# A change to a kernel

A Trainium2 kernel in Tile for eight cores. Each change is traced through the code before it is run; then its result is given, and at the end why.

## The inputs

From the reference program:

~~~python
kernel_name = 'mk_prb_d1_jaxref_r8_197b30'
_drawn_inputs = setup_float32
def setup_float32(seed: int=0):
    np.random.seed(seed)
    _w = jnp.asarray
    def _L0_attn_setup():
        import jax, jax.numpy as jnp
        import numpy as np
        import math
        HIDDEN = 128
        HEADS = 16
        HEAD_DIM = HIDDEN // HEADS
        key = jax.random.key(0)
        ks = jax.random.split(key, 7)
        B, S = (2, 256)
        scale = 1.0 / math.sqrt(HIDDEN)
        return {'x': jax.random.normal(ks[0], (B, S, HIDDEN), dtype=jnp.float32), 'Wq': jax.random.normal(ks[1], (HIDDEN, HIDDEN), dtype=jnp.float32) * scale, 'Wk': jax.random.normal(ks[2], (HIDDEN, HIDDEN), dtype=jnp.float32) * scale, 'Wv': jax.random.normal(ks[3], (HIDDEN, HIDDEN), dtype=jnp.float32) * scale, 'Wo': jax.random.normal(ks[4], (HIDDEN, HIDDEN), dtype=jnp.float32) * scale, 'quantum_phase': jax.random.normal(ks[5], (HEADS, HEAD_DIM), dtype=jnp.float32), 'quantum_amplitude': jnp.ones((HEADS, HEAD_DIM), dtype=jnp.float32)}
    _L0_attn_in = _L0_attn_setup()
    def _L0_ffn_setup():
        import jax, jax.numpy as jnp
        import numpy as np
        TOP_K = 2
        key = jax.random.key(0)
        k1, k2, k3, k4 = jax.random.split(key, 4)
        B, S, H, F, E = (2, 256, 128, 352, 8)
        hidden_states = jax.random.normal(k1, (B, S, H), dtype=jnp.float32)
        wqkv = jax.random.normal(k2, (3 * E, H), dtype=jnp.float32) * 0.02
        w1 = jax.random.normal(k3, (E, 2 * F, H), dtype=jnp.float32) * 0.02
        w2 = jax.random.normal(k4, (E, H, F), dtype=jnp.float32) * 0.02
        return {'hidden_states': hidden_states, 'wqkv': wqkv, 'w1': w1, 'w2': w2}
    _L0_ffn_in = _L0_ffn_setup()
    _d = {'L0_attn_x': _L0_attn_in['x'], 'L0_attn_Wq': _L0_attn_in['Wq'], 'L0_attn_Wk': _L0_attn_in['Wk'], 'L0_attn_Wv': _L0_attn_in['Wv'], 'L0_attn_Wo': _L0_attn_in['Wo'], 'L0_attn_quantum_phase': _L0_attn_in['quantum_phase'], 'L0_attn_quantum_amplitude': _L0_attn_in['quantum_amplitude'], 'L0_ffn_wqkv': _L0_ffn_in['wqkv'], 'L0_ffn_w1': _L0_ffn_in['w1'], 'L0_ffn_w2': _L0_ffn_in['w2']}
    _x0 = _d['L0_attn_x']
    _d['L0_attn_x'] = jax.random.normal(jax.random.fold_in(jax.random.key(0), 1), (1, 2048, 128), dtype=_x0.dtype)
    del _x0
    return _d
def setup_float32(seed=0):
    import zlib
    import numpy as np
    out = dict(_drawn_inputs(seed))
    spreads = {'L0_attn_quantum_amplitude': (1.0, 0.6)}
    factors = {'L0_attn_Wq': 3.564,
     'L0_attn_Wk': 3.18,
     'L0_attn_quantum_phase': 3.175,
     'L0_ffn_wqkv': 8.0,
     'L0_ffn_w1': 8.0,
     'L0_ffn_w2': 8.0}
    for name, (base, spread) in spreads.items():
        noise = np.random.default_rng([zlib.crc32(name.encode()), seed]).standard_normal(out[name].shape)
        drawn = base * np.exp(spread * noise) if base else spread * noise
        out[name] = jnp.asarray(drawn.astype(out[name].dtype))
    for name, factor in factors.items():
        out[name] = (out[name] * factor).astype(out[name].dtype)
    return out
def setup_inputs():
    return {k: jnp.asarray(v).astype(jnp.bfloat16) for k, v in setup_float32(0).items()}
~~~

## The kernel

This version passes the check below. Lines that stand in the diff are not repeated here, as marked.

~~~python
import contextlib
import math
import numpy as np
import ml_dtypes
import concourse.bass as bass
import concourse.tile as tile
from concourse import mybir
F32 = mybir.dt.float32
F16 = mybir.dt.float16
BF = mybir.dt.bfloat16
I32 = mybir.dt.int32
OP = mybir.AluOpType
AF = mybir.ActivationFunctionType
AX = mybir.AxisListType
CORES = ("core_a", "core_b", "hbm")
# ... lines 16 to 22 stand in the diff
        "L0_attn_Wq": (None, CORES),
        "L0_attn_Wk": (None, CORES),
        "L0_attn_Wv": (None, CORES),
        "L0_attn_quantum_phase": (CORES, None),
        "L0_attn_quantum_amplitude": (CORES, None),
# ... lines 28 to 34 stand in the diff
    shape[axis] = n
    return a.to_broadcast(shape)
def kernel(tc: tile.TileContext, ins: dict, outs: list) -> None:
    nc = tc.nc
    x = ins["L0_attn_x"]
    out = outs[0]
    w1, w2, wqkv = ins["L0_ffn_w1"], ins["L0_ffn_w2"], ins["L0_ffn_wqkv"]
    Wo = ins["L0_attn_Wo"]
    tok = (np.arange(128)[:, None] * T + np.arange(T)[None, :]).astype(np.float64)
    ang = 2 * np.pi * tok / S
    sel_np = np.zeros((128, 18))
    for g in range(4):
        for d in range(9):
            sel_np[32 * g + d, 9 * (g % 2) + d] = 1.0
    tri_np = np.broadcast_to(np.tril(np.ones((8, 8)), -1).reshape(1, 64), (128, 64))
    c32_np = np.concatenate([np.cos(ang), np.sin(ang), np.eye(128), sel_np, tri_np], 1).astype(np.float32)
# ... lines 51 to 56 stand in the diff
    d32 = nc.inline_tensor(c32_np, name="c_f32")
    d16 = nc.inline_tensor(c16_np, name="c_b16")
    ET = mybir.EngineType
    with contextlib.ExitStack() as es:
        P = es.enter_context(tc.sbuf_pool(name="main", bufs=1))
        WK = es.enter_context(tc.sbuf_pool(name="work", bufs=2))
        PS = es.enter_context(tc.psum_pool(name="psS", bufs=2))
        PA = es.enter_context(tc.psum_pool(name="psA", bufs=1))
        PM = es.enter_context(tc.psum_pool(name="psM", bufs=3))
# ... lines 66 to 198 stand in the diff
            for j in range(4):
# ... lines 200 to 276 stand in the diff
        mx = P.tile([128, 2, 24], F32, name="mx")
        pe = P.tile([128, 2, 8, 8], F32, name="pe")
        pm = P.tile([128, 2, 8], F32, name="pm")
        den = P.tile([128, 2, 8], F32, name="den")
        lg = P.tile([128, 2, 8], F32, name="lg")
        rk = P.tile([128, 2, 8, 8], F32, name="rk")
        rq = P.tile([128, 2, 8, 8], F32, name="rq")
        mk = P.tile([128, 2, 8], F32, name="mk")
        top = P.tile([128, 2], F32, name="top")
# ... lines 286 to 294 stand in the diff
                nc.tensor.transpose(pt[:, t, :], xno[:, t, :], idf)
            nc.vector.tensor_copy(xT32[:], pt[:])
            nc.vector.tensor_copy(xTb[:], xT32[:].rearrange("p t c -> p (t c)"))
            pt = misc([128, 24], BF)
            nc.tensor.transpose(pt[:], wr[:], idb[0:24, 0:24])
            nc.vector.tensor_copy(wrT[:], pt[:])
        def router1():
            pr = misc([128, 2, 24], F32)
            for t in range(2):
                nc.tensor.matmul(pr[:, t, :], lhsT=xT32[:, t, :], rhs=wrT[:], start=True, stop=True)
            nc.vector.tensor_copy(mx[:], pr[:])
            nc.vector.tensor_tensor(pe[:], bc(mx[:, :, 0:8], 3, 8), bc(mx[:, :, 8:16], 2, 8), OP.mult)
            nc.vector.tensor_reduce(pm[:], pe[:], AX.X, OP.max)
            nc.vector.tensor_tensor(pe[:], pe[:], bc(pm[:], 3, 8), OP.subtract)
        def router2():
            nc.scalar.activation(pe[:], pe[:], AF.Exp)
        def router3():
            nc.vector.tensor_reduce(den[:], pe[:], AX.X, OP.add)
            nc.vector.reciprocal(den[:], den[:])
            nc.vector.tensor_tensor(pe[:], pe[:], bc(den[:], 3, 8), OP.mult)
            nc.vector.tensor_tensor(pe[:], pe[:], bc(mx[:, :, 16:24], 2, 8), OP.mult)
            nc.vector.tensor_reduce(lg[:], pe[:], AX.X, OP.add)
            nc.vector.tensor_tensor(rk[:], bc(lg[:], 2, 8), bc(lg[:], 3, 8), OP.is_equal)
            nc.vector.tensor_tensor(rk[:], rk[:], bc(tri, 1, 2), OP.mult)
            nc.vector.tensor_tensor(rq[:], bc(lg[:], 2, 8), bc(lg[:], 3, 8), OP.is_gt)
            nc.vector.tensor_tensor(rk[:], rk[:], rq[:], OP.add)
            nc.vector.tensor_reduce(mk[:], rk[:], AX.X, OP.add)
            nc.vector.tensor_scalar(mk[:], mk[:], 2.0, None, OP.is_lt)
            nc.vector.tensor_reduce(top[:], lg[:], AX.X, OP.max)
            nc.vector.tensor_tensor(lg[:], lg[:], bc(top[:], 2, 8), OP.subtract)
        def router4():
            nc.scalar.activation(lg[:], lg[:], AF.Exp)
        def router5():
            nc.vector.tensor_tensor(lg[:], lg[:], mk[:], OP.mult)
            nc.vector.tensor_reduce(cden[:], lg[:], AX.X, OP.add)
            nc.vector.reciprocal(cden[:], cden[:])
            nc.vector.scalar_tensor_tensor(cw[:], lg[:], 0.5, bc(cden[:], 2, 8), OP.mult, OP.mult)
        base = P.tile([128, T, 128], BF, name="base")
        evy = P.tile([128, 8, 2, 128], BF, name="evy")
        ysend = P.tile([128, 2, 128], BF, name="ysend")
        yacc = P.tile([128, 2, 128], F32, name="yacc")
# ... lines 336 to 381 stand in the diff
                else:
                    dst = ysend if e == 7 else yacc
# ... lines 384 to 528 stand in the diff
~~~

## The check

Each version is built for the chip and then run in the instruction-level simulator with its race detector on. The run must end, and the outputs must be finite and agree with the reference within bounds. A version can fail by a data race, a semaphore race, a deadlock, NaN or inf, wrong values, a read of memory that it has not written, or a refusal by the build. The simulator fills memory that was never written with NaN and refuses most reads of bytes that still belong to an earlier tile. Tile gives a tile its slot at its first write; tiles of one tag take their slots in the order in which the code first writes them, while other ready work may be reordered; a deadlock over slots is found when the kernel is built.

## Change 1, to the kernel above

~~~diff
--- before.py
+++ after.py
@@ -16,7 +16,7 @@
 ALL = [list(range(8))]
 S = 2048
 T = 16
-OFF = 60.0
+OFF = 64.0
 MS = 64.0
 def input_shard_spec():
     return {
@@ -28,7 +28,7 @@
         "L0_ffn_w1": (CORES, None, None),
         "L0_ffn_w2": (CORES, None, None),
     }
-BLOCKS = [(0, 2), (2, 4), (6, 4), (10, 4), (14, 2)]
+NB, NP = 8, 8
 def bc(ap, axis, n):
     a = ap.unsqueeze(axis)
     shape = list(a.shape)
@@ -51,6 +51,7 @@
     sh = np.zeros((128, 128))
     sh[(np.arange(128) + 1) % 128, np.arange(128)] = 1.0
     c16_np = np.concatenate([
+        np.eye(128).astype(ml_dtypes.bfloat16).view(np.uint16),
         (np.eye(128) - 1.0 / 128).astype(ml_dtypes.bfloat16).view(np.uint16),
         np.eye(128).astype(np.float16).view(np.uint16),
         sh.astype(np.float16).view(np.uint16)], 1).view(ml_dtypes.bfloat16)
@@ -66,133 +67,144 @@
         es.enter_context(tc.manual_schedule(engines={ET.PE, ET.Activation, ET.DVE, ET.SP}))
         def misc(shape, dt):
             return PM.tile(shape, dt, name="m", tag="m")
-        xs = P.tile([128, T, 128], BF, name="xs")
+        xs = P.tile([128, T + 2, 128], BF, name="xs")
         xv = x.rearrange("o (p t) h -> (o p) t h", t=T)
+        ph = P.tile([128, 16], BF, name="ph")
+        am = P.tile([128, 16], BF, name="am")
+        c16 = P.tile([128, 512], BF, name="c16")
+        c32 = P.tile([128, 242], F32, name="c32")
+        wn = P.tile([128, 3, 16], BF, name="wn")
+        nc.scalar.dma_start(out=ph[:], in_=ins["L0_attn_quantum_phase"].rearrange("h d -> (h d)").partition_broadcast(128))
+        nc.scalar.dma_start(out=c16[:], in_=d16[:])
+        nc.scalar.dma_start(out=am[:], in_=ins["L0_attn_quantum_amplitude"].rearrange("h d -> (h d)").partition_broadcast(128))
         for q in range(4):
             nc.sync.dma_start(out=xs[:, 4 * q:4 * q + 4, :], in_=xv[:, 4 * q:4 * q + 4, :])
-        ph = P.tile([128, 16], BF, name="ph")
-        nc.gpsimd.dma_start(out=ph[:], in_=ins["L0_attn_quantum_phase"].rearrange("h d -> (h d)").partition_broadcast(128))
-        am = P.tile([128, 16], BF, name="am")
-        nc.gpsimd.dma_start(out=am[:], in_=ins["L0_attn_quantum_amplitude"].rearrange("h d -> (h d)").partition_broadcast(128))
-        wn = P.tile([128, 3, 16], BF, name="wn")
         for i, n in enumerate(("q", "k", "v")):
             nc.gpsimd.dma_start(out=wn[:, i, :], in_=ins["L0_attn_W" + n][:, :])
-        c16 = P.tile([128, 384], BF, name="c16")
-        nc.sync.dma_start(out=c16[:], in_=d16[:])
-        c32 = P.tile([128, 242], F32, name="c32")
+        pid = nc.sync.partition_id()
+        nc.sync.dma_start(out=xs[:, T:T + 2, :], in_=xv[:, bass.ds(pid * 2, 2), :])
+        xo = xs[:, T:T + 2, :]
         nc.sync.dma_start(out=c32[:], in_=d32[:])
-        w1n = P.tile([128, 6, 128], BF, name="w1n")
+        w1n = P.tile([88, 8, 128], BF, name="w1n")
         w2n = P.tile([128, 352], BF, name="w2n")
-        for half in range(2):
-            r0 = 352 * half
-            nc.sync.dma_start(out=w1n[:, 3 * half:3 * half + 2, :], in_=w1[0, r0:r0 + 256, :].rearrange("(c p) h -> p c h", p=128))
-            nc.sync.dma_start(out=w1n[0:96, 3 * half + 2, :], in_=w1[0, r0 + 256:r0 + 352, :])
+        nc.sync.dma_start(out=w1n[:], in_=w1[0, :, :].rearrange("(c p) h -> p c h", p=88))
         nc.sync.dma_start(out=w2n[:], in_=w2[0, :, :])
         wr = P.tile([24, 128], BF, name="wr")
         nc.sync.dma_start(out=wr[:], in_=wqkv[:, :])
-        pid = nc.sync.partition_id()
-        xo = P.tile([128, 2, 128], BF, name="xo")
-        nc.sync.dma_start(out=xo[:], in_=xv[:, bass.ds(pid * 2, 2), :])
-        wo = P.tile([16, 8, 128], BF, name="wo")
-        nc.sync.dma_start(out=wo[:], in_=Wo.rearrange("(r p) c -> p r c", p=16))
-        cmat, idh, shm = c16[:, 0:128], c16[:, 128:256].bitcast(F16), c16[:, 256:384].bitcast(F16)
+        wo = P.tile([128, 128], BF, name="wo")
+        nc.sync.dma_start(out=wo[:], in_=Wo[:, :])
+        idb, cmat, idh, shm = c16[:, 0:128], c16[:, 128:256], c16[:, 256:384].bitcast(F16), c16[:, 384:512].bitcast(F16)
         cs = c32[:, 0:32].rearrange("p (a t) -> p a t", a=2)
         idf, sel, tri = c32[:, 32:160], c32[:, 160:178], c32[:, 178:242].rearrange("p (a b) -> p a b", a=8)
-        idb_t = P.tile([128, 128], BF, name="idb")
-        idb = idb_t[:]
-        nc.gpsimd.memset(idb, 1.0)
-        nc.gpsimd.affine_select(out=idb, in_=idb, compare_op=OP.is_equal, fill=0.0, base=0, pattern=[[-1, 128]], channel_multiplier=1)
         KN = P.tile([128, T, 2, 32], F16, name="KN")
-        QN = P.tile([128, T, 2, 32], F16, name="QN")
+        QN = P.tile([128, T, 2, 2, 32], F16, name="QN")
         V = P.tile([128, T, 2, 32], F16, name="V")
         KS = P.tile([128, 2, 2, 32], F16, name="KS")
         WS = P.tile([128, 1088], BF, name="WS")
-        flat = lambda t: t[:].rearrange("p t h d -> p (t h d)").bitcast(mybir.dt.uint32)
+        U32 = mybir.dt.uint32
+        flat = lambda t: t[:].rearrange("p t h d -> p (t h d)").bitcast(U32)
         nc.vector.memset(flat(KN), 0)
-        nc.vector.memset(flat(QN), 0)
-        nc.vector.memset(flat(KS), 0)
+        nc.vector.memset(QN[:].rearrange("p t r h d -> p (t r h d)").bitcast(U32), 0)
+        nc.vector.memset(KS[:].rearrange("p r h d -> p (r h d)").bitcast(U32), 0)
         nc.vector.memset(KN[:, :, :, 0:1], MS)
-        eps = P.tile([128, 1], F32, name="eps")
-        nc.vector.memset(eps[:], 1e-5)
         nc.gpsimd.memset(flat(V), 0)
         nc.gpsimd.memset(V[:, :, :, 8:9], 1.0)
         nc.gpsimd.memset(WS[96:128, 960:1088], 0.0)
         nc.scalar.preload_act_table(AF.Sin)
+        mo = P.tile([128, 4, 16], F32, name="mo")
+        RND = 1.5 * 2.0 ** 23
+        nc.vector.tensor_scalar(mo[:, 0, :], ph[:], 1.0 / (2 * math.pi), 0.25, OP.mult, OP.add)
+        nc.vector.tensor_scalar(mo[:, 1, :], mo[:, 0, :], RND, -RND, OP.add, OP.add)
+        nc.vector.tensor_tensor(mo[:, 2, :], mo[:, 0, :], mo[:, 1, :], OP.subtract)
+        nc.scalar.activation(mo[:, 3, :], mo[:, 2, :], AF.Sin, scale=6.283185)
         xT = P.tile([128, T, 128], BF, name="xT")
-        st = P.tile([128, T, 6], F32, name="st")
-        def xq(q):
+        st = P.tile([128, T + 2, 6], F32, name="st")
+        def xq(q, eng):
             pt = misc([128, 4, 128], BF)
             for t in range(4):
                 nc.tensor.transpose(pt[:, t, :], xs[:, 4 * q + t, :], idb)
-            nc.scalar.copy(xT[:, 4 * q:4 * q + 4, :], pt[:])
-            for t in range(4 * q, 4 * q + 4):
+            eng(xT[:, 4 * q:4 * q + 4, :], pt[:])
+        def stats(t0, t1):
+            for t in range(t0, t1):
                 nc.vector.bn_stats(st[:, t, :], xs[:, t, :])
-        xq(0)
-        xq(1)
-        mo = P.tile([128, 4, 16], F32, name="mo")
-        mi = P.tile([128, 16], I32, name="mi")
-        nc.vector.tensor_scalar(mo[:, 0, :], ph[:], math.pi / 2, None, OP.add)
-        nc.vector.tensor_scalar(mi[:], mo[:, 0, :], 1.0 / (2 * math.pi), None, OP.mult)
-        nc.vector.tensor_copy(mo[:, 1, :], mi[:])
-        nc.vector.scalar_tensor_tensor(mo[:, 2, :], mo[:, 1, :], -2 * math.pi, mo[:, 0, :], OP.mult, OP.add)
-        nc.vector.tensor_scalar(mo[:, 2, :], mo[:, 2, :], 3.1415925, -3.1415925, OP.min, OP.max)
-        nc.scalar.activation(mo[:, 3, :], mo[:, 2, :], AF.Sin)
-        psw = misc([128, 3, 16], F32)
-        nc.tensor.matmul(psw[:].rearrange("p a b -> p (a b)"), lhsT=cmat, rhs=wn[:].rearrange("p a b -> p (a b)"), start=True, stop=True)
-        xq(2)
+        nc.scalar.preload_act_table(AF.Sqrt)
+        xq(0, nc.scalar.copy)
+        stats(0, 4)
+        xq(1, nc.scalar.copy)
+        stats(4, 8)
         mod2 = P.tile([128, 2, 16], F32, name="mod2")
         nc.vector.scalar_tensor_tensor(mod2[:, 0, :], mo[:, 3, :], 8.0 ** -0.25, am[:], OP.mult, OP.mult)
         nc.vector.scalar_tensor_tensor(mod2[:, 1, :], mo[:, 3, :], 2.0 ** -0.5, am[:], OP.mult, OP.mult)
+        xq(2, nc.scalar.copy)
+        psw = misc([128, 3, 16], F32)
+        nc.tensor.matmul(psw[:].rearrange("p a b -> p (a b)"), lhsT=cmat, rhs=wn[:].rearrange("p a b -> p (a b)"), start=True, stop=True)
         wc = P.tile([128, 48], F16, name="wc")
         nc.vector.tensor_tensor(wc[:, 0:32].rearrange("p (a b) -> p a b", a=2), psw[:, 0:2, :], bc(mod2[:, 0, :], 1, 2), OP.mult)
         nc.vector.tensor_tensor(wc[:, 32:48], psw[:, 2, :], mod2[:, 1, :], OP.mult)
-        xq(3)
-        so = P.tile([128, 2, 6], F32, name="so")
-        mvo = P.tile([128, 2, 2], F32, name="mvo")
-        ro = P.tile([128, 2], F32, name="ro")
-        def own_stats():
-            for t in range(2):
-                nc.vector.bn_stats(so[:, t, :], xo[:, t, :])
-                nc.vector.bn_aggr(mvo[:, t, :], so[:, t, :])
+        xq(3, nc.scalar.copy)
+        stats(8, 18)
+        wt = PS.tile([128, 2, 1024], BF, name="wt", tag="s")
         pj = PS.tile([128, T, 64], F32, name="pj", tag="s")
         for t in range(T):
             nc.tensor.matmul(pj[:, t, 0:48], lhsT=xT[:, t, :], rhs=wc[:], start=True, stop=True)
         kq = P.tile([128, T, 16], F32, name="kq")
         nc.scalar.activation(kq[:], pj[:, :, 16:32], AF.Square)
-        va = P.tile([128, 4, T], F32, name="va")
+        T2 = T + 2
+        va = P.tile([128, 5, T2], F32, name="va")
         nc.vector.tensor_tensor(va[:, 0, :], st[:, :, 1], st[:, :, 4], OP.subtract)
         nc.vector.tensor_tensor(va[:, 1, :], st[:, :, 2], st[:, :, 5], OP.add)
-        nc.vector.scalar_tensor_tensor(va[:, 0, :], va[:, 0, :], 0.25, va[:, 0, :], OP.mult, OP.mult)
-        nc.vector.scalar_tensor_tensor(va[:, 2, :], va[:, 1, :], 1.0 / 128, va[:, 0, :], OP.mult, OP.add)
-        rs = P.tile([128, T], F32, name="rs")
-        nc.scalar.activation(rs[:], va[:, 2, :], AF.Sqrt, bias=eps[:])
-        nc.vector.tensor_scalar(va[:, 3, :], va[:, 2, :], 1e-5, None, OP.add)
+        nc.vector.scalar_tensor_tensor(va[:, 2, :], va[:, 0, :], 0.25, va[:, 0, :], OP.mult, OP.mult)
+        nc.vector.tensor_scalar(va[:, 1, :], va[:, 1, :], 1.0 / 128, 1e-5, OP.mult, OP.add)
+        nc.vector.tensor_tensor(va[:, 3, :], va[:, 1, :], va[:, 2, :], OP.add)
+        nc.vector.reciprocal(va[:, 4, :], va[:, 3, :])
+        rs = P.tile([128, T2], F32, name="rs")
+        nc.scalar.activation(rs[:], va[:, 4, :], AF.Sqrt)
+        nc.scalar.preload_act_table(AF.Exp)
         n2 = P.tile([128, T, 2], F32, name="n2")
+        nm = P.tile([128, 2], F32, name="nm")
+        oh = P.tile([128, T, 2], F32, name="oh")
         nc.vector.tensor_reduce(n2[:], kq[:].rearrange("p t (h d) -> p t h d", h=2), AX.X, OP.add)
-        nc.vector.reciprocal(va[:, 3, :], va[:, 3, :])
-        nc.vector.tensor_tensor(n2[:], n2[:], bc(va[:, 3, :], 2, 2), OP.mult)
-        nc.vector.reciprocal(rs[:], rs[:])
+        nc.vector.tensor_tensor(n2[:], n2[:], bc(va[:, 4, 0:T], 2, 2), OP.mult)
+        nc.vector.tensor_reduce(nm[:], n2[:].rearrange("p t h -> p h t"), AX.X, OP.max)
+        nc.vector.tensor_tensor(oh[:], n2[:], bc(nm[:], 1, T), OP.is_equal)
         ab = P.tile([128, 2, T], F32, name="ab")
-        nc.vector.tensor_tensor(ab[:], cs, bc(rs[:], 1, 2), OP.mult)
-        own_stats()
-        nc.scalar.activation(ro[:], mvo[:, :, 1], AF.Sqrt, bias=eps[:])
-        nc.scalar.preload_act_table(AF.Exp)
-        def rot(dst, c0):
+        nc.vector.tensor_tensor(ab[:], cs, bc(rs[:, 0:T], 1, 2), OP.mult)
+        def rot(dst, c0, t0, n):
             for a in range(2):
-                nc.vector.tensor_tensor(dst[:, :, :, 1 + 8 * a:9 + 8 * a],
-                                        pj[:, :, c0:c0 + 16].rearrange("p t (h d) -> p t h d", h=2),
-                                        bc(bc(ab[:, a, :], 2, 2), 3, 8), OP.mult)
-        rot(KN, 16)
-        nm = P.tile([128, 2, 2], F32, name="nm")
-        nc.vector.tensor_reduce(nm[:], n2[:].rearrange("p (u t) h -> p u h t", u=2), AX.X, OP.max)
-        oh = P.tile([128, T, 2], F16, name="oh")
-        nc.vector.tensor_tensor(oh[:].rearrange("p (u t) h -> p u t h", u=2), n2[:].rearrange("p (u t) h -> p u t h", u=2), bc(nm[:], 2, 8), OP.is_equal)
+                nc.vector.tensor_tensor(dst[:, t0:t0 + n, :, 1 + 8 * a:9 + 8 * a],
+                                        pj[:, t0:t0 + n, c0:c0 + 16].rearrange("p t (h d) -> p t h d", h=2),
+                                        bc(bc(ab[:, a, t0:t0 + n], 2, 2), 3, 8), OP.mult)
+        def qrot(t0, n):
+            rot(QN[:, :, 0], 0, t0, n)
+            nc.vector.tensor_copy(QN[:, t0:t0 + n, 1], QN[:, t0:t0 + n, 0])
+        qrot(0, 2)
+        rot(KN, 16, 0, T)
         kp = P.tile([128, T, 2, 16], F16, name="kp")
         nc.vector.tensor_tensor(kp[:], KN[:, :, :, 1:17], bc(oh[:], 3, 16), OP.mult)
-        rot(QN, 0)
         with nc.allow_low_precision(reason="one-hot sum"):
-            for u in range(2):
-                nc.vector.tensor_reduce(KS[:, u, :, 1:17], kp[:, 8 * u:8 * u + 8].rearrange("p t h d -> p h d t"), AX.X, OP.add)
+            nc.vector.tensor_reduce(KS[:, 0, :, 1:17], kp[:].rearrange("p t h d -> p h d t"), AX.X, OP.add)
+        nc.vector.tensor_copy(KS[:, 1], KS[:, 0])
+        def qxpose(dst, t0, eng):
+            pt = misc([128, 2, 128], F16)
+            for t in range(2):
+                nc.tensor.transpose(pt[:, t, :], QN[:, t0 + t].rearrange("p r h d -> p (r h d)"), idh)
+            eng(dst, pt[:])
+        QT1 = {}
+        def qt1(b):
+            QT1[b] = WK.tile([128, 2, 128], F16, name="qt1", tag="qt1")
+            qxpose(QT1[b][:], 2 * b, nc.scalar.copy if b == 0 else nc.vector.tensor_copy)
+        qt1(0)
+        for c in range(8):
+            nc.tensor.transpose(wt[:, 0, 88 * c:88 * c + 88], w1n[:, c, :], idb[0:88, 0:88])
+        for c in range(3):
+            n = 96 if c == 2 else 128
+            nc.tensor.transpose(wt[0:n, 1, 128 * c:128 * c + 128], w2n[:, 128 * c:128 * c + n], idb)
+        WA = P.tile([128, 8, 1088], BF, name="WA")
+        def share(dst, src, pat="R p f -> S p R f"):
+            with tc.collective(replica_groups=ALL, shared_outs=[dst], sems=1) as cc:
+                (recv,) = cc.sems
+                inc = cc.remote_dma_broadcast_einops(dst, src, remote_sem=recv, repeat=pat)
+                cc.wait_inc(recv, inc, acquire=[dst])
         KT = P.tile([128, 8, 128], F16, name="KT")
         for i in range(2):
             pt = misc([128, 4, 128], F16)
@@ -200,77 +212,40 @@
                 jp = 4 * i + j
                 nc.tensor.transpose(pt[:, j, :], KN[:, 2 * jp:2 * jp + 2, :, :].rearrange("p t h d -> p (t h d)"), idh)
             nc.scalar.copy(KT[:, 4 * i:4 * i + 4, :], pt[:])
-        QR = P.tile([128, T, 2, 64], F16, name="QR")
-        def qxpose(dst, t0, n, eng):
-            for r in range(2):
-                nc.gpsimd.tensor_copy(QR[:, t0:t0 + n, r, :], QN[:, t0:t0 + n].rearrange("p t h d -> p t (h d)"))
-            pt = misc([128, n, 128], F16)
-            for t in range(n):
-                nc.tensor.transpose(pt[:, t, :], QR[:, t0 + t].rearrange("p r d -> p (r d)"), idh)
-            eng(dst, pt[:])
-        QT1 = P.tile([128, T, 128], F16, name="QT1")
-        qxpose(QT1[:, 0:2, :], 0, 2, nc.vector.tensor_copy)
-        KST = P.tile([128, 2, 128], F16, name="KST")
-        pt = misc([128, 2, 128], F16)
-        ks4 = P.tile([128, 2, 2, 64], F16, name="ks4")
-        nc.vector.tensor_copy(ks4[:], bc(KS[:].rearrange("p u h d -> p u (h d)"), 2, 2))
-        for u in range(2):
-            nc.tensor.transpose(pt[:, u, :], ks4[:, u].rearrange("p r d -> p (r d)"), idh)
+        nc.scalar.copy(WS[:, 0:704], wt[:, 0, 0:704])
+        nc.scalar.copy(WS[:, 704:960], wt[:, 1, 0:256])
+        nc.scalar.copy(WS[0:96, 960:1088], wt[0:96, 1, 256:384])
+        share(WA[:], WS[:])
+        KST = P.tile([128, 128], F16, name="KST")
+        pt = misc([128, 128], F16)
+        nc.tensor.transpose(pt[:], KS[:].rearrange("p r h d -> p (r h d)"), idh)
         nc.vector.tensor_copy(KST[:], pt[:])
-        sms = {}
-        def submax(b, g):
-            t0, n = BLOCKS[b]
-            if b not in sms:
-                sms[b] = P.tile([128, 4, 2], F32, name=f"sm{b}")
-            sm = sms[b]
-            h, par = g % 2, g // 2
-            ps = misc([128, 2, 256], F32)
-            ts = [0, 1] if n == 2 else [par, par + 2]
-            for i, t in enumerate(ts):
-                nc.tensor.matmul(ps[:, i, :], lhsT=QT1[32 * g:32 * g + 32, t0 + t, :], rhs=KST[32 * g:32 * g + 32].rearrange("p u c -> p (u c)"), start=True, stop=True)
-            nc.vector.tensor_reduce(sm[:, ts[0]:ts[1] + 1:ts[1] - ts[0], h], ps[:], AX.X, OP.max)
+        q2s = {}
+        def submax(b):
+            ps = misc([128, 2, 2, 128], F32)
+            for t in range(2):
+                for h in range(2):
+                    g = 2 * t + h
+                    nc.tensor.matmul(ps[:, t, h, :], lhsT=QT1[b][32 * g:32 * g + 32, t, :], rhs=KST[32 * g:32 * g + 32, :], start=True, stop=True)
+            sm = WK.tile([128, 2, 2], F32, name="sm", tag="sm")
+            nc.vector.tensor_reduce(sm[:], ps[:], AX.X, OP.max)
+            nc.vector.tensor_scalar(QN[:, 2 * b:2 * b + 2, :, :, 0], bc(sm[:], 2, 2), OFF, -1.0 / MS, OP.add, OP.mult)
         def q2make(b):
-            t0, n = BLOCKS[b]
-            nc.vector.tensor_scalar(QN[:, t0:t0 + n, :, 0], sms[b][:, 0:n, :], OFF, -1.0 / MS, OP.add, OP.mult)
-            q2 = WK.tile([128, 4, 128], F16, name="qt2", tag="qt2")
-            qxpose(q2[:, 0:n, :], t0, n, nc.vector.tensor_copy)
-            return q2
-        submax(0, 0)
-        submax(0, 1)
-        q2s = {0: q2make(0)}
+            q2s[b] = WK.tile([128, 2, 128], F16, name="qt2", tag="qt2")
+            qxpose(q2s[b][:], 2 * b, nc.vector.tensor_copy)
+        submax(0)
+        qrot(2, 14)
+        q2make(0)
         vr = P.tile([128, T + 1, 16], F16, name="vr")
-        nc.vector.tensor_tensor(vr[:, 0:T, :], pj[:, :, 32:48], bc(rs[:], 2, 16), OP.mult)
-        psv = misc([128, 16], F32)
-        nc.tensor.matmul(psv[:], lhsT=shm, rhs=vr[:, 0, :], start=True, stop=True)
-        def qt1_rest(q):
-            qxpose(QT1[:, q[0]:q[0] + q[1], :], q[0], q[1], nc.scalar.copy)
-        qt1_rest((2, 4))
-        nc.vector.tensor_copy(vr[:, T, :], psv[:])
-        for h in range(2):
-            nc.vector.tensor_tensor(V[:, :, h, 0:8], vr[:, 0:T, 8 * h:8 * h + 8], vr[:, 1:T + 1, 8 * h:8 * h + 8], OP.add)
-        qt1_rest((6, 4))
-        qt1_rest((10, 4))
-        qt1_rest((14, 2))
-        pt = misc([128, 704], BF)
-        for c in range(6):
-            half, cc = divmod(c, 3)
-            n = 96 if cc == 2 else 128
-            nc.tensor.transpose(pt[:, 352 * half + 128 * cc:352 * half + 128 * cc + n], w1n[0:n, c, :], idb[0:n, 0:n])
-        nc.vector.tensor_copy(WS[:, 0:704], pt[:])
-        pt = misc([128, 3, 128], BF)
-        for c in range(3):
-            n = 96 if c == 2 else 128
-            nc.tensor.transpose(pt[0:n, c, :], w2n[:, 128 * c:128 * c + n], idb)
-        nc.vector.tensor_copy(WS[:, 704:960], pt[:, 0:2, :].rearrange("p c f -> p (c f)"))
-        nc.vector.tensor_copy(WS[0:96, 960:1088], pt[0:96, 2, :])
-        WA = P.tile([128, 8, 1088], BF, name="WA")
-        def share(dst, src, pat="R p f -> S p R f"):
-            with tc.collective(replica_groups=ALL, shared_outs=[dst], sems=1) as cc:
-                (recv,) = cc.sems
-                inc = cc.remote_dma_broadcast_einops(dst, src, remote_sem=recv, repeat=pat)
-                cc.wait_inc(recv, inc, acquire=[dst])
-        share(WA[:], WS[:])
+        nc.vector.tensor_tensor(vr[:, 0:T, :], pj[:, :, 32:48], bc(rs[:, 0:T], 2, 16), OP.mult)
+        def vmake():
+            psv = misc([128, 16], F32)
+            nc.tensor.matmul(psv[:], lhsT=shm, rhs=vr[:, 0, :], start=True, stop=True)
+            nc.vector.tensor_copy(vr[:, T, :], psv[:])
+            for h in range(2):
+                nc.vector.tensor_tensor(V[:, :, h, 0:8], vr[:, 0:T, 8 * h:8 * h + 8], vr[:, 1:T + 1, 8 * h:8 * h + 8], OP.add)
         xno = P.tile([128, 2, 128], F32, name="xno")
+        mo2 = P.tile([128, 2], F32, name="mo2")
         xT32 = P.tile([128, 2, 128], F32, name="xT32")
         xTb = P.tile([128, 256], BF, name="xTb")
         wrT = P.tile([128, 24], F32, name="wrT")
@@ -286,9 +261,10 @@
         cden = P.tile([128, 2], F32, name="cden")
         cw = P.tile([128, 2, 8], F32, name="cw")
         def own_xn():
-            nc.vector.reciprocal(ro[:], ro[:])
-            for t in range(2):
-                nc.vector.tensor_scalar(xno[:, t, :], xo[:, t, :], mvo[:, t, 0:1], ro[:, t:t + 1], OP.subtract, OP.mult)
+            nc.vector.tensor_tensor(mo2[:], st[:, T:T2, 1], st[:, T:T2, 4], OP.add)
+            nc.vector.tensor_scalar(mo2[:], mo2[:], 0.5, None, OP.mult)
+            for t in range(2):
+                nc.vector.tensor_scalar(xno[:, t, :], xo[:, t, :], mo2[:, t:t + 1], rs[:, T + t:T + t + 1], OP.subtract, OP.mult)
         def own_xT():
             pt = misc([128, 2, 128], F32)
             for t in range(2):
@@ -336,46 +312,51 @@
         F = {}
         def h1(dst, e, off, n):
             nc.tensor.matmul(dst, lhsT=WA[:, e, off:off + n], rhs=xTb[:], start=True, stop=True)
-        def f_pe1(e):
+        def f_pe1a(e):
             pa = misc([128, 2, 256], F32)
             for c in range(2):
                 h1(pa[:, c, :], e, 128 * c, 128)
+            F[e] = dict(pa=pa)
+        def f_pe1b(e):
             p2 = misc([128, 2, 256], F32)
             h1(p2[0:96, 0, :], e, 256, 96)
             h1(p2[0:96, 1, :], e, 608, 96)
-            F[e] = [pa, p2]
-        def f_act(e):
-            pa, p2 = F[e][:2]
-            th = WK.tile([128, 3, 256], F32, name="th", tag="th")
-            nc.scalar.activation(th[:, 0:2, :], pa[:], AF.Tanh, scale=0.5)
-            nc.scalar.activation(th[0:96, 2, :], p2[0:96, 0, :], AF.Tanh, scale=0.5)
-            F[e].append(th)
-        def f_dve1(e):
-            pa, p2, th = F[e]
-            u = WK.tile([128, 3, 256], F32, name="u", tag="u")
-            he = WK.tile([128, 3, 256], BF, name="he", tag="he")
-            nc.vector.scalar_tensor_tensor(u[:, 0:2, :], th[:, 0:2, :], 1.0, pa[:], OP.add, OP.mult)
+            F[e]["p2"] = p2
+        def f_act1(e):
+            f = F[e]
+            f["th"] = WK.tile([128, 3, 256], F32, name="th", tag="th")
+            nc.scalar.activation(f["th"][:, 0:2, :], f["pa"][:], AF.Tanh, scale=0.5)
+        def f_act2(e):
+            f = F[e]
+            nc.scalar.activation(f["th"][0:96, 2, :], f["p2"][0:96, 0, :], AF.Tanh, scale=0.5)
+        def f_dve1a(e):
+            f = F[e]
+            f["u"] = WK.tile([128, 3, 256], F32, name="u", tag="u")
+            f["he"] = WK.tile([128, 3, 256], BF, name="he", tag="he")
+            nc.vector.scalar_tensor_tensor(f["u"][:, 0:2, :], f["th"][:, 0:2, :], 1.0, f["pa"][:], OP.add, OP.mult)
+        def f_dve1b(e):
+            f = F[e]
+            u, th, p2 = f["u"], f["th"], f["p2"]
             nc.vector.scalar_tensor_tensor(u[0:96, 2, :], th[0:96, 2, :], 1.0, p2[0:96, 0, :], OP.add, OP.mult)
-            nc.vector.tensor_tensor(he[0:96, 2, :], u[0:96, 2, :], p2[0:96, 1, :], OP.mult)
-            F[e] += [u, he]
+            nc.vector.tensor_tensor(f["he"][0:96, 2, :], u[0:96, 2, :], p2[0:96, 1, :], OP.mult)
         def f_pe2(e):
             pg = misc([128, 2, 256], F32)
             for c in range(2):
                 h1(pg[:, c, :], e, 352 + 128 * c, 128)
-            F[e].append(pg)
+            F[e]["pg"] = pg
         def f_dve2(e):
-            pa, p2, th, u, he, pg = F[e]
-            nc.vector.tensor_tensor(he[:, 0:2, :], u[:, 0:2, :], pg[:], OP.mult)
+            f = F[e]
+            nc.vector.tensor_tensor(f["he"][:, 0:2, :], f["u"][:, 0:2, :], f["pg"][:], OP.mult)
         def f_pe3(e):
-            he = F[e][4]
+            he = F[e]["he"]
             py = misc([128, 2, 128], F32)
             for t in range(2):
                 for c in range(3):
                     n = 96 if c == 2 else 128
                     nc.tensor.matmul(py[:, t, :], lhsT=he[0:n, c, 128 * t:128 * t + 128], rhs=WA[0:n, e, 704 + 128 * c:832 + 128 * c], start=(c == 0), stop=(c == 2))
-            F[e].append(py)
+            F[e]["py"] = py
         def f_dve3(e):
-            py = F[e][6]
+            py = F[e]["py"]
             for t in range(2):
                 if e == 0:
                     nc.vector.tensor_scalar(yacc[:, t, :], py[:, t, :], cw[:, t, e:e + 1], None, OP.mult)
@@ -384,145 +365,115 @@
                     nc.vector.scalar_tensor_tensor(dst[:, t, :], py[:, t, :], cw[:, t, e:e + 1], yacc[:, t, :], OP.mult, OP.add)
         def ffn_share():
             share(evy[:].rearrange("p r t c -> p r (t c)"), ysend[:].rearrange("p t c -> p (t c)"))
-            nc.gpsimd.tensor_tensor(base[:], evy[:].rearrange("p r t c -> p (r t) c"), xs[:], OP.add)
-        slots = []
-        for b, (t0, n) in enumerate(BLOCKS):
-            ns = 2 * n
-            for k in range(ns):
-                slots.append((b, k, ns))
-        NS = len(slots)
-        first = {b: i for i, (b, k, ns) in reversed(list(enumerate(slots)))}
-        pts, accs, o = {}, {}, {}
-        def scores(i, par):
-            b, k, ns = slots[i]
-            n = BLOCKS[b][1]
-            q2 = q2s[b]
-            sc = PS.tile([128, 2, 512], F32, name="sc", tag="s")
-            jps = [k] if n == 4 else [2 * k, 2 * k + 1]
-            w = 128 * n
-            for jj, jp in enumerate(jps):
-                for h in range(2):
-                    g = 2 * par + h
-                    nc.tensor.matmul(sc[:, h, jj * w:jj * w + w], lhsT=KT[32 * g:32 * g + 32, jp, :], rhs=q2[32 * g:32 * g + 32, 0:n, :].rearrange("p t c -> p (t c)"), start=True, stop=True)
+            nc.gpsimd.tensor_tensor(base[:], evy[:].rearrange("p r t c -> p (r t) c"), xs[:, 0:T, :], OP.add)
+        NS = NB * NP
+        pts, o = {}, {}
+        acc = PA.tile([128, 2, 256], F32, name="acc")
+        def scores(i):
+            b, jp = divmod(i, NP)
+            sc = PS.tile([128, 4, 256], F32, name="sc", tag="s")
+            for g in range(4):
+                nc.tensor.matmul(sc[:, g, :], lhsT=KT[32 * g:32 * g + 32, jp, :], rhs=q2s[b][32 * g:32 * g + 32].rearrange("p t c -> p (t c)"), start=True, stop=True)
             return sc
-        def expo(i, par, sc):
-            pt = WK.tile([128, 2, 512], BF, name="pt", tag="pt", bufs=8)
+        def expo(i, sc):
+            pt = WK.tile([128, 4, 256], BF, name="pt", tag="pt", bufs=5)
             nc.scalar.activation(pt[:], sc[:], AF.Exp)
-            pts[i, par] = pt
+            pts[i] = pt
         def pv(i):
-            b, k, ns = slots[i]
-            n = BLOCKS[b][1]
-            if k == 0:
-                accs[b] = PA.tile([128, 512], F32, name="acc", tag="acc")
-            acc = accs[b]
-            w = 128 * n
-            jps = [k] if n == 4 else [2 * k, 2 * k + 1]
-            for jj, jp in enumerate(jps):
-                for par in range(2):
-                    for h in range(2):
-                        g = 2 * par + h
-                        nc.tensor.matmul(acc[32 * g:32 * g + 32, 0:w], lhsT=V[:, 2 * jp + par, h, :], rhs=pts[i, par][:, h, jj * w:jj * w + w], start=(jp == 0), stop=(jp == 7))
+            b, jp = divmod(i, NP)
+            for g in range(4):
+                nc.tensor.matmul(acc[32 * g:32 * g + 32, b % 2, :], lhsT=V[:, 2 * jp + g // 2, g % 2, :], rhs=pts[i][:, g, :], start=(jp == 0), stop=(jp == NP - 1))
         def fin1(b):
-            n = BLOCKS[b][1]
-            oT = WK.tile([128, 512], F32, name="oT", tag="oT")
-            nc.vector.tensor_copy(oT[:, 0:128 * n], accs[b][:, 0:128 * n])
+            oT = WK.tile([128, 256], F32, name="oT", tag="oT")
+            nc.vector.tensor_copy(oT[:], acc[:, b % 2, :])
             o[b] = [oT]
         def fin2(b):
-            n = BLOCKS[b][1]
             oT = o[b][0]
-            nat = misc([128, 4, 2, 9], F32)
-            for t in range(n):
+            nat = misc([128, 2, 2, 9], F32)
+            for t in range(2):
                 nc.tensor.matmul(nat[:, t].rearrange("p h d -> p (h d)"), lhsT=oT[:, 128 * t:128 * t + 128], rhs=sel, start=True, stop=True)
-            rl = WK.tile([128, 4, 2], F32, name="rl", tag="rl")
-            nc.vector.reciprocal(rl[:, 0:n], nat[:, 0:n, :, 8])
-            on = WK.tile([128, 4, 2, 8], F16, name="on", tag="on")
-            nc.vector.tensor_tensor(on[:, 0:n], nat[:, 0:n, :, 0:8], bc(rl[:, 0:n], 3, 8), OP.mult)
+            rl = WK.tile([128, 2, 2], F32, name="rl", tag="rl")
+            nc.vector.reciprocal(rl[:], nat[:, :, :, 8])
+            on = WK.tile([128, 2, 2, 8], F16, name="on", tag="on")
+            nc.vector.tensor_tensor(on[:], nat[:, :, :, 0:8], bc(rl[:], 3, 8), OP.mult)
             o[b].append(on)
         def fin3(b):
-            n = BLOCKS[b][1]
             on = o[b][1]
-            po = misc([16, 4, 128], F16)
-            for t in range(n):
+            po = misc([16, 2, 128], F16)
+            for t in range(2):
                 nc.tensor.transpose(po[:, t, :], on[:, t].rearrange("p h d -> p (h d)"), idh)
-            osend = WK.tile([16, 512], F16, name="osend", tag="osend")
-            nc.vector.tensor_copy(osend[:, 0:128 * n], po[:, 0:n].rearrange("p t c -> p (t c)"))
-            ev = P.tile([16, 8, 128 * n], F16, name=f"ev{b}")
-            share(ev[:], osend[:, 0:128 * n])
+            osend = WK.tile([16, 256], F16, name="osend", tag="osend")
+            nc.vector.tensor_copy(osend[:], po[:].rearrange("p t c -> p (t c)"))
+            ev = P.tile([128, 256], F16, name=f"ev{b}")
+            share(ev[:], osend[:], "R p f -> S (R p) f")
             o[b].append(ev)
         def fin4(b):
-            t0, n = BLOCKS[b]
             ev = o[b][2]
-            pf = misc([128, 4, 128], F32)
-            for t in range(n):
-                for r in range(8):
-                    nc.tensor.matmul(pf[:, t, :], lhsT=ev[:, r, 128 * t:128 * t + 128], rhs=wo[:, r, :], start=(r == 0), stop=(r == 7))
-            ot = WK.tile([128, 4, 128], BF, name="ot", tag="ot")
-            nc.vector.tensor_tensor(ot[:, 0:n], pf[:, 0:n], base[:, t0:t0 + n, :], OP.add)
-            nc.sync.dma_start(out=out.rearrange("o (p t) h -> (o p) t h", t=T)[:, t0:t0 + n, :], in_=ot[:, 0:n])
+            pf = misc([128, 2, 128], F32)
+            for t in range(2):
+                nc.tensor.matmul(pf[:, t, :], lhsT=ev[:, 128 * t:128 * t + 128], rhs=wo[:], start=True, stop=True)
+            ot = WK.tile([128, 2, 128], BF, name="ot", tag="ot")
+            nc.vector.tensor_tensor(ot[:], pf[:], base[:, 2 * b:2 * b + 2, :], OP.add)
+            nc.sync.dma_start(out=out.rearrange("o (p t) h -> (o p) t h", t=T)[:, 2 * b:2 * b + 2, :], in_=ot[:])
+        C = {i: [] for i in range(NS + 8)}
         A = {i: [] for i in range(NS + 8)}
-        X = {i: [] for i in range(NS + 8)}
-        Y = {i: [] for i in range(NS + 8)}
+        M = {i: [] for i in range(NS + 8)}
         def at(d, i, f, *a):
             d[i].append((f, a))
-        def mkq2(b):
-            q2s[b] = q2make(b)
-        for b in range(1, 5):
-            i0 = first[b - 1]
-            ns = first[b] - i0
-            n = BLOCKS[b][1]
-            gs = [0, 1] if n == 2 else [0, 1, 2, 3]
-            if ns == 4:
-                for g in gs:
-                    at(Y, i0 + g // 2, submax, b, g)
-                at(X, i0 + 3, mkq2, b)
-            else:
-                for g in gs:
-                    at(Y, i0 + 1 + g, submax, b, g)
-                at(X, i0 + 6, mkq2, b)
-        at(Y, 1, own_xn)
-        at(Y, 2, own_xT)
-        at(X, 3, router1)
-        at(A, 4, router2)
-        at(Y, 4, router3)
-        at(A, 5, router4)
-        at(Y, 5, router5)
-        for e in range(8):
-            i = 5 + 3 * e
-            at(Y, i, f_pe1, e)
-            at(A, i + 1, f_act, e)
-            at(Y, i + 1, f_dve1, e)
-            at(Y, i + 1, f_pe2, e)
-            at(X, i + 2, f_dve2, e)
-            at(Y, i + 2, f_pe3, e)
-            at(X, i + 3, f_dve3, e)
-        at(X, 29, ffn_share)
-        for b in range(4):
-            i = first[b + 1] + 2
-            at(X, i, fin2, b)
-            at(X, i + 1, fin3, b)
-        at(Y, NS, fin4, 0)
-        at(Y, NS, fin4, 1)
-        at(Y, NS, fin4, 2)
+        for b in range(1, NB):
+            i = NP * (b - 1)
+            at(M, i + 1, qt1, b)
+            at(C, i + 3, submax, b)
+            at(M, i + 5, q2make, b)
+        at(A, 0, vmake)
+        at(A, 1, own_xn)
+        at(M, 3, own_xT)
+        at(M, 5, router1)
+        at(A, 7, router2)
+        at(A, 7, router3)
+        at(A, 9, router4)
+        at(A, 9, router5)
+        seq = [(f_pe1a, 0), (f_pe1b, 0), (f_pe2, 0)]
+        for e in range(1, 8):
+            seq += [(f_pe1a, e), (f_pe3, e - 1), (f_pe1b, e), (f_pe2, e)]
+        seq += [None, (f_pe3, 7)]
+        P0, NPR = 6, 18
+        for k, it in enumerate(seq):
+            if it is None:
+                continue
+            f, e = it
+            i = 2 * (P0 + k * NPR // len(seq)) + 1
+            at(M, i, f, e)
+            for g in {f_pe1a: [f_act1, f_dve1a], f_pe1b: [f_act2, f_dve1b], f_pe2: [f_dve2], f_pe3: [f_dve3]}[f]:
+                at(A, i + 1, g, e)
+        yl = 2 * (P0 + (len(seq) - 1) * NPR // len(seq)) + 2
+        at(A, yl, ffn_share)
+        for b in range(NB - 1):
+            at(A, NP * b + 9, fin1, b)
+            at(M, NP * b + 11, fin2, b)
+            at(M, NP * b + 13, fin3, b)
+        for b in range(6):
+            at(M, yl + 11 + 2 * b, fin4, b)
         def run(d, i):
-            for f, a in d[i]:
+            for f, a in d.get(i, []):
                 f(*a)
         for i in range(NS):
-            sc = scores(i, 0)
-            expo(i, 0, sc)
+            sc = scores(i)
+            run(C, i)
+            expo(i, sc)
             run(A, i)
-            if i >= 2:
-                pv(i - 2)
-                if slots[i - 2][1] == slots[i - 2][2] - 1:
-                    fin1(slots[i - 2][0])
-            run(X, i)
-            sc = scores(i, 1)
-            expo(i, 1, sc)
-            run(Y, i)
+            if i % 2:
+                if i >= 3:
+                    pv(i - 3)
+                    pv(i - 2)
+                run(M, i)
         pv(NS - 2)
         pv(NS - 1)
-        fin1(4)
-        fin2(4)
-        fin3(4)
-        run(Y, NS)
-        fin4(3)
-        fin4(4)
+        fin1(7)
+        fin2(7)
+        fin3(7)
+        for i in range(NS, NS + 8):
+            run(A, i)
+            run(M, i)
+        fin4(6)
+        fin4(7)
~~~

### Trace

1. The diff, hunk by hunk.
   - `OFF` 60 to 64. `BLOCKS` is replaced by `NB, NP = 8, 8`.
   - `c16_np` gains a bf16 identity, so `c16` has 512 columns.
   - Setup: `xs` gets T+2 rows (the core's own rows inside it), loads move queues, `w1n` is `[88, 8, 128]`, `wo` is `[128, 128]`, `QN` carries its duplicate, `KS` keeps one anchor key, and `wt` is a second setup tile of tag "s".
   - `qt1`, `submax` and `q2make` work per two-row block, with `sm`, `qt1` and `qt2` in the `work` pool.
   - `own_xn` takes mean and `rs` from `st`.
   - The FFN is split into finer pieces.
   - Attention loop: `sc` `[128, 4, 256]`, `pt` with bufs=5, one static `acc` `[128, 2, 256]`, and schedules `C`, `A`, `M`.

2. Constants and loads. `c16` has four 128-column slices, matched by `idb`, `cmat`, `idh`, `shm`. The scalar queue writes it before any transpose uses `idb`. `w1n` holds 8 chunks of 88 rows: 8 × 88 = 704, and the second half starts at 4 × 88 = 352, where `f_pe2` reads. `xs[:, T:T+2]` is filled by the `bass.ds(pid * 2, 2)` DMA before `stats(8, 18)` reads rows 16 and 17. `base` uses `xs[:, 0:T, :]`. These shapes close.

3. Sine argument. `ph/(2π) + 0.25`, minus its rounding by `RND`, lies in about ±0.5; scale 6.283185 gives ±π. VectorE computes in fp32 by the Trainium skill's VectorE page, so the rounding trick holds. It closes.

4. PSUM space. `wt` is 2 × 1024 × 2 = 4096 B, `pj` 16 × 64 × 4 = 4096 B, `sc` 4 × 256 × 4 = 4096 B: two banks each, two slots, four banks. `acc` is 2048 B, one bank. `PM` takes three. Total eight, so it fits.

5. Tag "s" at the start. First writes: `pj`, `wt`, `sc(0)`, `sc(1)`. `wt` is last read by the three `WS` copies; `pj` is last read by `qrot(2, 14)` and the `vr` product, all issued before `scores(0)`. No cycle appears.

6. Query and anchor. Does `qt1` see a nonzero column 0? `QN` is zeroed, `qrot` writes columns 1 to 16, and `submax(b)` writes column 0 only after `qt1(b)`: for b = 1, M(1), C(3), then `q2make` at M(5). Shapes `QN[:, 2b:2b+2, :, :, 0]` and `bc(sm[:], 2, 2)` are both `[128, 2, 2, 2]`. The shift is common to all keys of a query, so normalisation cancels it. Nothing printed shows an overflow.

7. `misc` with three slots. `seq` has 33 entries over 18 odd trips, so at most two FFN tiles per trip; k = 0, 1 fall at i = 13, and k = 32 at i = 47. Their readers run in `A` at i + 1, before the next `M`. At i = 13, `q2make` opens and closes its tile, two FFN tiles stay open, and `fin3` uses the remaining one. `submax` in `C` runs after the even trip's readers. No slot cycle is found.

8. FFN order. `f_pe2(0)` k = 2 is i = 15, `f_dve2(0)` is A(16), and `f_pe3(0)` k = 4 is i = 17. For e = 7: `f_pe2` k = 30, i = 45; `f_dve2` A(46); `f_pe3` M(47); `f_dve3` then `ffn_share` at A(48), in list order. `fin4` starts at M(59). This closes.

9. `pt` with bufs=5. On an odd trip, `expo(i)` makes i−3 to i live: four tiles. `pv(i - 3)` and `pv(i - 2)` then release two. Five slots suffice.

10. `acc` and its bits. `start=(jp == 0)` of block b clears the whole bank in quadrant g, the other half included, by the Trainium skill's PSUM page. Does that break block b−1? `pv` runs in index order, so block b−1 has issued jp = 7 before block b issues jp = 0; no later accumulation needs the cleared bits. The DVE copy of one half against PE writes to the other half is ordered by Tile's bank tracking within a tensor. That suspicion closes.

11. When does `fin1` read? The loop says `run(A, i)`, and only after it, `if i % 2:` with `pv(i - 3)` and `pv(i - 2)`. First trips: i = 3 issues pv 0, 1; i = 5 issues 2, 3; i = 7 issues 4, 5; i = 9 issues 6, 7. The schedule is `at(A, NP * b + 9, fin1, b)`, so for b = 0 it is A(9). On trip 9 the sequence is `scores(9)`, `expo(9)`, `run(A, 9)` with `router4`, `router5`, `fin1(0)`, and only then `pv(6)`, `pv(7)`. `nc.vector.tensor_copy(oT[:], acc[:, b % 2, :])` is therefore traced before the jp = 6 and jp = 7 matmuls of its own block.

12. Does anything put those matmuls first? Dependencies follow the traced accesses: the copy reads what pv 0 to 5 wrote, and pv 6 and 7 become later writers that wait for the copy. The order is enforced the wrong way round, with no race. Middle trip, b = 3: `fin1(3)` in A(33), while pv 30 and 31 are issued later on trip 33. Last, b = 6: `fin1(6)` in A(57), pv 54 and 55 afterwards. Block 7 is right: `pv(NS - 2)` and `pv(NS - 1)` precede `fin1(7)`.

13. Consequence. `oT` for blocks 0 to 6 holds sums over jp 0 to 5: 12 of the 16 key rows, numerator and denominator alike. The denominator stays positive. The late products land in `acc` and, for blocks 0 to 5, are overwritten by block b + 2's start. The PSUM page says that hardware allows a synchronised read of a partial sum. With `Wq`, `Wk` and the phase scaled up, attention is uneven, and a query whose heavy key lies in rows 12 to 15 gets a clearly different average. Seven eighths of the output rows are affected.

14. Remaining places. `fin4` multiplies `ev` `[128, 256]` by `wo` with rows 16R + p, which matches `"S (R p) f"`. `fin4` indices 59 to 69 stay within the drained range up to 71, after `fin3(5)` at 53. These close.

15. Weighing. The early `fin1` is fixed by program order on every schedule and drops a quarter of the keys for seven blocks. No race, slot cycle or build refusal was found ahead of it. The forecast is finite but wrong output.

Verdict before the run: it gives wrong values (chance of passing: 4 in 100).

### Result

The version failed with a data race.

~~~text
concourse.bass_interp.WorkerRaceCondition: Worker process crashed during simulation: 1 (exit code 1), 2 (exit code 1), 3 (exit code 1), 4 (exit code 1), 5 (exit code 1), 6 (exit code 1), 7 (exit code 1), 8 (exit code 1)
Worker 1 raised bass_rust.PsumBankConflict: PSUM bank conflict (core 0): PE WRITE(m_300) and the earlier PE WRITE(m_300) both use PSUM bank 6, partitions 0-31, and nothing orders them: the earlier instruction is PE instruction #112 and engine PE is only synchronized with PE instructions through #110. PSUM collision: two Tensor Engine matmuls from different row tiles (stationary operands at SBUF partitions 0 and 32, tiling mode 32x128) write the same PSUM bank quadrant (partitions 0-127 and 0-127) without ordering. The PE array runs different row tiles of one tiling mode concurrently; on trn2 t [cut]
Prior Instruction I-301 :  PE Matmult wait:S[Activation_88]>=9 out=[dt.float32@m_300_set:[[512, 128], [1, 128]]] in=[dt.float16@KST_296_set:[[128, 32], [1, 128]], dt.float16@qt1_258_set:[[256, 32], [1, 128]]] start_tensor_calc=True stop_tensor_calc=True tile_size=(32, 128) tile_position=(0, 0) ldweights=False  layer=timed_kernel
Current Instruction I-302 :  PE Matmult out=[dt.float32@m_300_set+128:[[512, 128], [1, 128]]] in=[dt.float16@KST_296_set+4096:[[128, 32], [1, 128]], dt.float16@qt1_258_set+8192:[[256, 32], [1, 128]]] start_tensor_calc=True stop_tensor_calc=True tile_size=(32, 128) tile_position=(32, 0) ldweights=False  layer=timed_kernel
Prior Instruction Traceback:
File "kernel.py", line 236, in kernel
submax(0)
File "kernel.py", line 229, in submax
nc.tensor.matmul(ps[:, t, h, :], lhsT=QT1[b][32 * g:32 * g + 32, t, :], rhs=KST[32 * g:32 * g + 32, :], start=True, stop=True)
~~~

## Trying a fix

The message, cut after "on trn2 t", names two TensorE writes to `m_300`, PSUM bank 6: I-301 from row tile 0, I-302 from row tile 32, with nothing ordering them. Change 1 made `ps = misc([128, 2, 2, 128], F32)`, 2048 bytes, so all four `g` of `submax` share one bank. The Trainium skill's PSUM page forbids that for different row tiles. `sc[:, g, :]` repeats the slip: `g` 0, 1 share one bank and 2, 3 the next. Here each row tile is to get its own bank. `submax` can use `h` alone, since rows 64 to 127 duplicate 0 to 63. `scores` must pair two `jp` with two `g`; four banks per `sc`, double-buffered, would not fit. The early `fin1` of steps 11 and 12 is mended too, by moving it to `M`.

~~~diff
--- before.py
+++ after.py
@@ -223,11 +223,10 @@
         q2s = {}
         def submax(b):
-            ps = misc([128, 2, 2, 128], F32)
-            for t in range(2):
-                for h in range(2):
-                    g = 2 * t + h
-                    nc.tensor.matmul(ps[:, t, h, :], lhsT=QT1[b][32 * g:32 * g + 32, t, :], rhs=KST[32 * g:32 * g + 32, :], start=True, stop=True)
             sm = WK.tile([128, 2, 2], F32, name="sm", tag="sm")
-            nc.vector.tensor_reduce(sm[:], ps[:], AX.X, OP.max)
+            for h in range(2):
+                ps = misc([128, 2, 128], F32)
+                for t in range(2):
+                    nc.tensor.matmul(ps[:, t, :], lhsT=QT1[b][32 * h:32 * h + 32, t, :], rhs=KST[32 * h:32 * h + 32, :], start=True, stop=True)
+                nc.vector.tensor_reduce(sm[:, :, h], ps[:], AX.X, OP.max)
             nc.vector.tensor_scalar(QN[:, 2 * b:2 * b + 2, :, :, 0], bc(sm[:], 2, 2), OFF, -1.0 / MS, OP.add, OP.mult)
         def q2make(b):
@@ -371,8 +370,11 @@
         acc = PA.tile([128, 2, 256], F32, name="acc")
         def scores(i):
-            b, jp = divmod(i, NP)
+            b, k = divmod(i, NP)
             sc = PS.tile([128, 4, 256], F32, name="sc", tag="s")
-            for g in range(4):
-                nc.tensor.matmul(sc[:, g, :], lhsT=KT[32 * g:32 * g + 32, jp, :], rhs=q2s[b][32 * g:32 * g + 32].rearrange("p t c -> p (t c)"), start=True, stop=True)
+            for jj in range(2):
+                jp = k - k % 2 + jj
+                for h in range(2):
+                    g = 2 * (k % 2) + h
+                    nc.tensor.matmul(sc[:, 2 * h + jj, :], lhsT=KT[32 * g:32 * g + 32, jp, :], rhs=q2s[b][32 * g:32 * g + 32].rearrange("p t c -> p (t c)"), start=True, stop=True)
             return sc
         def expo(i, sc):
@@ -381,7 +383,10 @@
             pts[i] = pt
         def pv(i):
-            b, jp = divmod(i, NP)
-            for g in range(4):
-                nc.tensor.matmul(acc[32 * g:32 * g + 32, b % 2, :], lhsT=V[:, 2 * jp + g // 2, g % 2, :], rhs=pts[i][:, g, :], start=(jp == 0), stop=(jp == NP - 1))
+            b, k = divmod(i, NP)
+            for jj in range(2):
+                jp = k - k % 2 + jj
+                for h in range(2):
+                    g = 2 * (k % 2) + h
+                    nc.tensor.matmul(acc[32 * g:32 * g + 32, b % 2, :], lhsT=V[:, 2 * jp + k % 2, h, :], rhs=pts[i][:, 2 * h + jj, :], start=(jp == 0), stop=(jp == NP - 1))
         def fin1(b):
             oT = WK.tile([128, 256], F32, name="oT", tag="oT")
@@ -450,5 +455,5 @@
         at(A, yl, ffn_share)
         for b in range(NB - 1):
-            at(A, NP * b + 9, fin1, b)
+            at(M, NP * b + 9, fin1, b)
             at(M, NP * b + 11, fin2, b)
             at(M, NP * b + 13, fin3, b)
~~~

Each bank of `sc` and each `ps` tile now takes writes from one row tile. A pair of trips still covers two `jp` and four `g`, and every quadrant of `acc` gets its own start at `jp` 0 and stop at 7. PSUM stays at eight banks. `submax` takes one more `misc` tile, but no earlier one is open then, and `M` runs after `pv(i - 2)`. Another fault that the early stop hid, in the new broadcast or the numeric range, is the main risk. Chance of passing: 80 in 100.

The patched version passed the check.

The run confirms a build and simulation free of the bank conflict, with right values; the patched version was not run on a chip. It cures the fault: each bank of `sc` and each `ps` tile takes one row tile. `submax` gives up its two row tiles at partitions 64 and 96 and its single reduction, and a trip of `scores` uses two row tiles instead of four. Moving `fin1` was not tested alone.

## Why change 1 failed

Tile gives two TensorE instructions queue order only. The Trainium skill's PSUM page says that different row tiles may not access one bank at the same time, and that software must order them. Before the change, one `g` per `ps` and one bank per `h` in `sc` kept them apart. The fault is real on a chip: that page measured error 1004 at four or more fp32 columns per matmul, and here 128 and 256 are written.

The trace in hindsight. What step 6 states holds, but it left a gap: it checked the shapes around `submax` but never placed its matmuls' row tiles in a bank. Step 4 counted `sc` as two banks without asking which `g` lands in which. The removed code showed the guard: `def submax(b, g):` gave each call one `g`, and `sc[:, h, jj * w:jj * w + w]` with `w` at most 512 gave each `h` its own bank.

Step 10 considered the order of the `pv` writes and the DVE reads; those matmuls all contract over 128 partitions, so they were not the case.

Steps 11 and 12 hold: `fin1` stood ahead of its block's last matmuls in the printed order. The first run stopped earlier and did not show it, and the patched version moved it together with the other repairs, so no run shows what it alone would have given. Step 15 found no race because steps 4 and 6 had not placed the row tiles in their banks, so the forecast named the wrong failure.

To carry over. When a change regroups matmuls whose stationary operands start at different 32-row partitions, work out in bytes which PSUM bank each row tile writes; two row tiles of one tiling mode in one bank and quadrant need an order that PE issue order does not give.
